# A change to a kernel

A Trainium2 kernel in raw Bass. Each change is traced through the code before it is run; then its result is given, and at the end why.

## The inputs

The reference program's inputs, by name, type and shape:

~~~text
x: float32 [6250, 128]
src: int32 [106250]
dst: int32 [106250]
edge_attr_64: float32 [106250, 64]
edge_weight: float32 [106250]
L0_gnn_We1: float32 [64, 128]
L0_gnn_be1: float32 [128]
L0_gnn_We2: float32 [128, 128]
L0_gnn_be2: float32 [128]
L0_gnn_Wt: float32 [1, 128]
L0_gnn_bt: float32 [128]
L0_gnn_Wn1: float32 [256, 128]
L0_gnn_bn1: float32 [128]
L0_gnn_Wn2: float32 [128, 128]
L0_gnn_bn2: float32 [128]
~~~

## The kernel

This version passes the check below. Parts that the changes do not touch are left out, as marked.

~~~python
from contextlib import ExitStack
import concourse.bass as bass
from concourse import mybir
ALU = mybir.AluOpType
ACT = mybir.ActivationFunctionType
AX_X = mybir.AxisListType.X
F32 = mybir.dt.float32
BF16 = mybir.dt.bfloat16
I32 = mybir.dt.int32
DVE_ENGINE = mybir.EngineType.DVE
PE_ENGINE = mybir.EngineType.PE
ACT_ENGINE = mybir.EngineType.Activation
# ... lines 13 to 15 left out
GE = TILES * P
# ... lines 17 to 27 left out
PAIR = 2
PE2 = PAIR * GE
EF_LAG, MSG_LAG, H_LAG, SUM_LAG, ADD_LAG, SUPER_LAG = 1, 2, 3, 3, 4, 6
# ... lines 31 to 43 left out
def gnn_kernel(nc, x, src, dst, edge_attr, edge_weight, We1, be1, We2, be2, Wt, bt, Wn1, bn1, Wn2, bn2, out):
# ... lines 45 to 49 left out
    PAIRS = G // PAIR
    BODY = 4
# ... lines 52 to 70 left out
    with ExitStack() as ctx:
# ... lines 72 to 84 left out
        be1_c, be2_c, wt_c, bt_c = (sb(n, [P, 1]) for n in ("be1_c", "be2_c", "wt_c", "bt_c"))
# ... lines 86 to 111 left out
        h1 = sb("h1", [P, 2, PE2])
# ... lines 113 to 123 left out
        table_sb = ([h1[:, b // 2, b % 2 * GE:(b % 2 + 1) * GE] for b in range(RING)] + [tw[:, 0, 0:GE]]
# ... lines 125 to 131 left out
        psH = psum("psH", [P, 2, GE])
        psT = psum("psT", [P, PAIR * 2 * P])
        psS = psum("psS", [P, 512])
# ... lines 135 to 143 left out
        end_banks = [psT[:, 0:C], psE[:, 1, 0:C], psH[:, 0, 0:C], psH[:, 1, 0:C]]
        ids_banks = [[psH[:, 0, :], psH[:, 1, :]], [psM[:, 0, :], psM[:, 1, :]]]
# ... lines 146 to 173 left out
        eaT_ps, eaT_ready, h1_ps, h1_ready, tw_ready = (
            sem(n) for n in ("eaT_ps", "eaT_ready", "h1_ps", "h1_ready", "tw_ready"))
        ef_ps, efw_ready, msg_ps, pre_ready, h_ready = (
            sem(n) for n in ("ef_ps", "efw_ready", "msg_ps", "pre_ready", "h_ready"))
        onehot_ready, hits_ready, last_counted = (sem(n) for n in ("onehot_ready", "hits_ready", "last_counted"))
        sum_ps, sums_ready, acc_added, y_copied = (
            sem(n) for n in ("sum_ps", "sums_ready", "acc_added", "y_copied"))
# ... lines 181 to 213 left out
        def wait(eng, semaphore, value):
            if not (isinstance(value, int) and value <= 0):
# ... lines 216 to 219 left out
        def live(i, k, lag):
            return not isinstance(i, int) or 0 <= i * BODY + k - lag < PAIRS
        def upto(n):
            return min(n, PAIRS) if isinstance(n, int) else n
        def super_at(i, k):
            return i * 2 + (k - SUPER_LAG) // 2
        def super_live(i, k):
            return k % 2 == 0 and (not isinstance(i, int) or 0 <= super_at(i, k) < SUPERS)
# ... lines 228 to 321 left out
        loads_act = [(we1[0:F, :], We1), (we1[F:2 * F, :], We1), (be1_c[:, :], be1.rearrange(col, a=1)),
# ... lines 323 to 412 left out
        def _(pool):
# ... lines 414 to 432 left out
            for p in range(RAW // PAIR, PAIRS):
                if p >= RAW // PAIR + BODY:
                    pool.wait_ge(pre_ready, added_for(p))
                    pool.nop(nofuse=True)
                for q in range(PAIR):
                    for t in range(TILES):
                        if p in FETCHED + ACT_FETCHED and q * TILES + t == PAIR * TILES - 1:
                            continue
                        if p < PAIRS - 1:
                            landed = landing(p, 0 if q * TILES + t < PART[0] else 1)[0]
                        else:
                            landed = last_gather_in[0 if q == 0 else 1 + t]
                        gather_rows(rows_of(p)[:, q, t * C:(t + 1) * C], table,
                                    src_e[:, p * PAIR + q, t:t + 1], landed,
                                    32 if p in FETCHED + ACT_FETCHED and q * TILES + t == PAIR * TILES - 2 else 16)
        @block.scalar
        def _(act):
            for to, of in loads_first:
                act.dma_start(to, of).then_inc(wn1_in, 16)
            for to, of in loads_act:
                act.dma_start(to, of).then_inc(weights_in, 16)
            act.wait_ge(zero_ready, 2)
            nc.scalar.activation(shift[:, 0:1], zero_c[:, :], ACT.Sigmoid).then_inc(full.y_done, 1)
            def zero_counts(b):
                at = slice(b * ZERO, min(N + W, (b + 1) * ZERO))
                nc.scalar.activation(counts[:, at], zero_c[:, :].to_broadcast([P, at.stop - at.start]), ACT.Copy)\
                    .then_inc(tables_zero, 1)
            for b, (rows, n) in enumerate(JOBS):
                act.wait_ge(xT_ps, b + 1)
                wait(act, table_ps, b - (RING - 1))
                nc.scalar.activation(xT[:, b % RING, 0:n, 0:rows],
                                     xT_banks[b % 2].rearrange("p (t n) -> p t n", t=BT)[:, 0:n, 0:rows],
                                     ACT.Copy).then_inc(xT_ready, 1)
                if b < len(BLOCKS):
                    zero_counts(b)
            act.wait_ge(weights_in, 16 * N_WEIGHTS)
            blocks = count_blocks(act, "act_blocks")
            act_staged = count_blocks(act, "act_staged")
            def copy_sums(g, k):
                act.wait_ge(sum_ps, g + 1)
                nc.scalar.activation(found[:, k % BODY, :, 0, :], pair_sums, ACT.Copy).then_inc(sums_ready, 1)
            def place_rows(p):
                act.wait_ge(pre_ready, p - (BODY - 1))
                to = rows_of(p)[:, PAIR - 1, (TILES - 1) * C:TILES * C]
                if p in FETCHED:
                    f = FETCHED.index(p)
                    act.wait_ge(rows_in[f % 2], (f // 2 + 1) * (16 * P))
                    nc.scalar.activation(to, fetched[:, f % 2, :], ACT.Copy).then_inc(placed, 1)
                else:
                    f = ACT_FETCHED.index(p)
                    act.wait_ge(act_rows_in[f % 2], (f // 2 + 1) * (16 * P))
                    nc.scalar.activation(to, act_fetched[:, f % 2, :], ACT.Copy).then_inc(act_placed, 1)
            def fetch_rows(s):
                f = sum(s >= begin for begin in ACT_BEGIN) - 1
                if f < 0:
                    return
                at, each = s - ACT_BEGIN[f], ACT_PARTS[f][0]
                if at * each >= P:
                    return
                if f == 0 and at == 0:
                    act.wait_ge(src_in, 48)
                    wait_table(act)
                if at == 0 and f > 1:
                    act.wait_ge(act_placed, f - 1)
                parts = range(at * each, min((at + 1) * each, P))
                rows = numbers_of(ACT_ENGINE, ACT_FETCHED[f], parts)
                for part, row in zip(parts, rows):
                    act.dma_start(act_fetched[part:part + 1, f % 2, :], table[bass.ds(row, 1), :])\
                        .then_inc(act_rows_in[f % 2], 16)
            def relu(at):
                return nc.scalar.activation(at, at, ACT.Relu)
            def last_step(at):
                copy_sums(PAIRS - 2, PAIRS - 2)
                act.wait_ge(last_pre, 1)
                relu(h[:, at, :]).then_inc(last_h, 1)
                for t in range(TILES):
                    act.wait_ge(last_pre, 2 + t)
                    relu(h[:, at + 1, t * C:(t + 1) * C]).then_inc(last_h, 1)
            def copy_raw(n):
                act.wait_ge(raw_xT_ps, n + 1)
                nc.scalar.activation(raw_xT, raw_bank, ACT.Copy).then_inc(raw_xT_ready, 1)
            def step(i, k):
                s = i * BODY + k
                if s >= PAIRS + 2:
                    if s == PAIRS + 2:
# ... lines 518 to 537 stand in the diff
                if s == 0:
                    act.wait_ge(table_out[0], 16 * RING)
                    relu_h1(s)
                if s == 1:
                    act.wait_ge(table_out[1], 16 * RING)
                if live(i, k, 0):
                    if s < BODY:
                        for n in ([], [0], [1], [2, 3])[s]:
                            weigh(n)
# ... lines 547 to 553 stand in the diff
            def weigh(s):
                act.wait_ge(ew_in[s % BODY], s // BODY * 16 + 16)
                wait(act, efw_ready, s - 1)
                of = ew[s // 2 % 2][:, s % 2 * PAIR:(s % 2 + 1) * PAIR, :]
                to = tw[:, s % 2, :]
                if s < RAW // PAIR:
                    to = to.rearrange("c (o q i p) -> c q o i p", o=2, q=PAIR, i=2)
                    of = of.rearrange("c q (p i o) -> c q o i p", i=2, o=2)
                    parts = [(to[:, q, :, :, :], of[:, q, :, :, :]) for q in range(PAIR)]
                else:
                    parts = [(to.rearrange("c (o m p) -> c o m p", o=2, p=P),
                              of.rearrange("c q (i o p) -> c o (q i) p", i=2, o=2))]
                for to, of in parts:
                    made = nc.scalar.activation(to, of, ACT.Sigmoid, bias=bt_c[:, :], scale=wt_c[:, :])
                made.then_inc(tw_ready, 1)
            def relu_h1(s):
                act.wait_ge(h1_ps, s + 1)
                nc.scalar.activation(h1[:, s % 2, :], psH[:, :, :].rearrange("p r e -> p (r e)"), ACT.Relu,
                                     bias=be1_c[:, :]).then_inc(h1_ready, 1)
            def copy_tiles(t):
                nc.scalar.activation(y_rows[:, t:t + 2, :].rearrange("p t c -> p (t c)"), y_ps, ACT.Copy)\
                    .then_inc(y_copied, 1)
            def make_rows(room, b, tiles):
                act.wait_ge(room.shift_ready, b + 1)
                act.nop(nofuse=True)
                for t in tiles:
                    nc.scalar.activation(room.x_at(b, t, 1).rearrange("p a c -> p (a c)"), room.y[:, t, :],
                                         ACT.Identity, bias=shift[:, t:t + 1], scale=rstd[:, t:t + 1])\
                        .then_inc(room.y_done, 1)
            def make_block(b):
                make_rows(full, b, range(BT))
                store_block(b)
            def store_block(b):
                act.wait_ge(full.y_done, b * BT + (BT + full.free))
                act.dma_start(out_blocks[:, bass.ds(b, 1), :], x_sb[:, bass.ds(b, 1), :]).then_inc(y_out, 16)
            def stage(b):
                for to, of in ((staged_counts, counts), (staged_sums, sums)):
                    nc.scalar.activation(to.rearrange("c (t p) -> c t p", t=BT),
                                         of[:, bass.ds(b * BN, BN)].rearrange("c (p t) -> c t p", t=BT), ACT.Copy)\
                        .then_inc(staged, 1)
            def stage_half(b):
                nc.scalar.activation(staged_sums.rearrange("c (t p) -> c t p", t=BT)[:, BT // 2:BT, :],
                                     sums[:, bass.ds(b * BN, BN)].rearrange("c (p t) -> c t p", t=BT)[:, BT // 2:BT, :],
                                     ACT.Copy).then_inc(end_staged, 1)
            def finish(i, k):
                if k == STAGE and 1 <= i <= TURNS:
                    low["before"] = low.get("now")
                if k == STAGE and 1 <= i < TURNS:
                    act.wait_ge(acc_added, (i * BODY - ADD_LAG + 1) * PAIR)
                    low["now"] = lowest_of(ACT_ENGINE, i)
                    finish_one(act, act_staged, low["now"], stage, True)
                if k == ROWS_AT and 2 <= i <= TURNS:
                    finish_one(act, blocks, low["before"], make_block, True)
            low = {}
            straight_line(act, step, finish)
            b = act.snap(blocks, min_val=0, max_val=FULL)
            with act.If(b < FULL):
                b = act.snap(blocks, min_val=0, max_val=FULL - 1)
                nc.scalar.activation(eps_root[:, :], eps_c[:, :], ACT.Sqrt)
                act.wait_ge(acc_added, G)
                stage_half(b)
                act.wait_ge(full.moments_ready, b * BT + BT)
                act.nop(nofuse=True)
                nc.scalar.activation(half[:, :], mean_var[:, :, 1], ACT.Sqrt, bias=eps_c[:, :],
                                     scale=ROOT_BY * ROOT_BY).then_inc(end_root, 1)
                make_rows(full, b, range(BT // 2))
                store_block(b)
                with act.If(b < FULL - 1):
                    with act.Fori(b + 1, FULL) as b:
                        make_block(b)
            act.wait_ge(y_out, 16 * (FULL + 1))
        @block.tensor
        def _(pe):
            def transpose_ids(a, b):
                rows = ids_f[0:ROWS[b], a, b, :].rearrange("g (j p) -> g j p", j=TILES)
                for q, j in enumerate(ORDER):
                    mm = nc.tensor.transpose(ids_banks[a][b][:, q * P:q * P + ROWS[b]], rows[:, j, :],
                                             ident[0:ROWS[b], 0:ROWS[b]])
                if a == 1 and b == 0:
                    rows = ids_f[0:RAW, a, b, :].rearrange("g (p j) -> g j p", j=TILES)
# ... lines 634 to 677 left out
            def more_windows(m, s, k, wide):
                with pe.If(wide >= W):
                    wait(pe, efw_ready, upto(s - EF_LAG))
                    if isinstance(m, int) and m == SUPERS - 1:
                        pe.wait_ge(last_h, 1 + TILES)
                    else:
                        pe.wait_ge(h_ready, s - (SUPER_LAG - 2))
                    for q in range(SG):
                        lo, hi = span_of(PE_ENGINE, m * SG + q)
                        with pe.If(hi - lo >= W):
                            with pe.Fori(lo + W, hi + 1, W):
                                pe.reg_add(windows, windows, 1)
                                n = pe.snap(windows, min_val=1)
                                pe.wait_ge(more_onehot, n)
                                for t in range(TILES):
                                    mm = nc.tensor.matmul(psE[:, 0, 0:W],
                                                          h[:, super_place(k) + q, t * C:(t + 1) * C],
                                                          onehot_more[:, t, :], start=(t == 0), stop=(t == TILES - 1))
                                mm.then_inc(more_sum, 1)
                                pe.wait_ge(more_added, n)
            def multiply_tile(rows, room, at, bank):
                nc.tensor.matmul(bank, room.sums[:, at], wn2[:, :], start=True, stop=False)
                return nc.tensor.matmul(bank, room.counts[:, at], bn2_all[:, :], start=False, stop=True)
            def node_tiles(b, t):
                if t == 0:
                    pe.wait_ge(staged, b * 2 + 2)
                    pe.nop(nofuse=True)
                for q in range(2):
                    mm = multiply_tile(P, full, slice((t + q) * P, (t + q + 1) * P), y_ps[:, q * C:(q + 1) * C])
                if t + 2 == BT:
                    mm.then_inc(full.y_ps, 1)
            def add_up_both(to, k, q, t):
                hot = onehot[:, (k - SUM_LAG) % 2, :, 0:W].rearrange("p (a t) w -> p t a w", a=PAIR)[:, t, :, :]
                return nc.tensor.matmul(to, h[:, (k - SUM_LAG) % BODY * PAIR + q, t * C:(t + 1) * C], hot,
                                        start=(t == 0), stop=(t == TILES - 1))
            def step(i, k):
                s = i * BODY + k
                if checked[PE_ENGINE] and super_live(i, k):
                    more_windows(super_at(i, k), s, k, widest_of(PE_ENGINE, super_at(i, k)))
                raw = isinstance(i, int) and i == 0
                if k == TILE and not (isinstance(i, int) and not 1 <= i < TURNS):
                    low["now"] = lowest_of(PE_ENGINE, i)
                if raw and k == 3:
                    raw_product(3)
                    pe.wait_ge(late_in, 32)
                if live(i, k, 0):
                    wait(pe, eaT_ready, s)
                    pe.wait_ge(ea_in[k], i * 16 + 16)
                    for q in range(PAIR):
                        for a in range(2):
                            mm = nc.tensor.transpose(psT[:, (q * 2 + a) * P:(q * 2 + a + 1) * P],
                                                     ea[k // 2][:, k % 2 * PAIR + q, a * P:(a + 1) * P], ident[:, :])
                    mm.then_inc(eaT_ps, 1)
                if raw and k < 3:
                    raw_transposes(k)
                if raw and k == 0:
                    pe.wait_ge(dst_moved, 2)
                    pe.wait_ge(table_ready, len(JOBS) - 1)
                    for r in range(2):
                        transpose_ids(1, r)
                late_sums = isinstance(i, int) and s in (SUM_LAG, PAIRS + 1)
                if not late_sums:
                    sums_step(i, k, s)
                if live(i, k, MSG_LAG):
                    g = s - MSG_LAG
                    if isinstance(i, int) and g == PAIRS - 1:
                        pe.wait_ge(pre_ready, PAIRS - 1)
                    if raw and k == MSG_LAG:
                        pe.wait_ge(dst_e_ready, 2)
                    pe.wait_ge(efw_ready, g + 1)
                    for q in range(PAIR):
                        for t in range(TILES):
                            at = t // 2 * (PAIR * 2) + q * 2 + t % 2
                            of = slice(at * P, (at + 1) * P)
                            mm = nc.tensor.matmul(psM[:, q, t * P:(t + 1) * P], efw[:, (k - MSG_LAG) % 2, of],
                                                  wn1[:, 1, :], start=True, stop=True)
                    mm.then_inc(msg_ps, 1)
                if raw and k == SUM_LAG:
                    pe.wait_ge(raw_ready, RAW - RAW_BEFORE)
                if late_sums:
                    sums_step(i, k, s)
# ... lines 759 to 766 stand in the diff
                        mm = nc.tensor.matmul(psH[:, a, :], we1[a * F:(a + 1) * F, :],
                                              eaT[a * F:(a + 1) * F, k % 2, :], start=True, stop=True)
                    mm.then_inc(h1_ps, 1)
                if raw and k in (0, 2):
                    raw_product(k)
                if live(i, k, EF_LAG):
# ... lines 773 to 780 stand in the diff
                    mm.then_inc(ef_ps, 1)
                if raw and k == 1:
                    raw_product(1)
                if raw and k == 2:
                    raw_transposes(3)
# ... lines 786 to 791 stand in the diff
                    g = s - SUM_LAG
                    if isinstance(i, int) and g == PAIRS - 1:
                        sum_last(k)
                    else:
                        for q in range(PAIR):
                            for t in range(TILES):
                                mm = add_up_both(sums_at[q], k, q, t)
                        mm.then_inc(sum_ps, 1)
            def sum_last(k):
                if not checked[PE_ENGINE]:
                    multiply_counts()
                pe.wait_ge(sums_ready, PAIRS - 1)
                for q in range(PAIR):
                    for t in range(TILES):
                        pe.wait_ge(last_h, 1 if q == 0 else 2 + t)
                        mm = add_up_both(last_banks[q], k, q, t)
                    mm.then_inc(sum_ps, 1)
            def multiply_counts():
                pe.wait_ge(last_counted, 2 * PAIR)
                nc.tensor.matmul(last.bank[0:LAST, 0:C], counts[:, FULL * BN:N], bn2_all[:, :], start=True, stop=False)
                b = pe.snap(blocks, min_val=0, max_val=FULL)
                with pe.If(b < FULL):
                    b = pe.snap(blocks, min_val=0, max_val=FULL - 1)
                    pe.wait_ge(staged, b * 2 + 1)
                    pe.nop(nofuse=True)
                    for t in range(BT):
                        nc.tensor.matmul(end_banks[t], staged_counts[:, t * P:(t + 1) * P], bn2_all[:, :],
                                         start=True, stop=False)
            def follow_gathers(s, part):
                p = s - MSG_LAG
                if isinstance(p, int) and RAW // PAIR <= p < PAIRS - 1:
                    landed, count = landing(p, part)
                    pe.wait_ge(landed, count)
            def raw_transposes(n):
                pe.wait_ge(raw_in[RAW_BEFORE + n], 16 * TILES)
                wait(pe, raw_ready, n)
                for q in range(TILES):
                    mm = nc.tensor.transpose(raw_bank[:, q * P:(q + 1) * P],
                                             raw_rows[RAW_BEFORE + n][:, q * C:(q + 1) * C], ident[:, :])
                mm.then_inc(raw_xT_ps, 1)
            def raw_product(n):
                pe.wait_ge(raw_xT_ready, n + 1)
                for q in range(TILES):
                    mm = nc.tensor.matmul(raw_bank[:, q * P:(q + 1) * P], raw_xT[:, q * P:(q + 1) * P],
                                          wn1[:, 0, :], start=True, stop=True)
                mm.then_inc(raw_ps, 1)
            def finish(i, k):
                pass
            def finish_all(b):
                pe.wait_ge(staged, b * 2 + 2)
                pe.nop(nofuse=True)
                for q in range(BT):
                    at = slice(q * P, (q + 1) * P)
                    mm = multiply_tile(P, full, at, full.bank[:, at])
                mm.then_inc(full.y_ps, 1)
            def end():
                if checked[PE_ENGINE]:
                    multiply_counts()
                pe.wait_ge(last_pre, 1 + TILES)
                pe.wait_ge(acc_added, G)
                nc.tensor.matmul(last.bank[0:LAST, 0:C], sums[:, FULL * BN:N], wn2[:, :], start=False, stop=True)\
                    .then_inc(last.y_ps, 1)
                b = pe.snap(blocks, min_val=0, max_val=FULL)
                with pe.If(b < FULL):
                    b = pe.snap(blocks, min_val=0, max_val=FULL - 1)
                    pe.wait_ge(staged, b * 2 + 2)
                    pe.nop(nofuse=True)
                    for t in range(BT):
                        if t == BT // 2:
                            pe.wait_ge(end_staged, 1)
                        nc.tensor.matmul(end_banks[t], staged_sums[:, t * P:(t + 1) * P], wn2[:, :],
                                         start=False, stop=True).then_inc(end_ps if t < BT - 1 else full.y_ps, 1)
                    with pe.If(b < FULL - 1):
                        with pe.Fori(b + 1, FULL) as b:
                            finish_all(b)
            low = {}
            main_loop(pe, PE_ENGINE, step, finish, end, {})
        @block.vector
        def _(dve):
            def cast(a, rows, b, done):
# ... lines 872 to 883 left out
            def add_bias(to, bank):
                rows, n = to.shape[0], to.shape[1] // C
                return nc.vector.tensor_tensor(
                    tiled(to), tiled(bank[0:rows, 0:n * C]),
                    bn1_all[0:rows, :].rearrange("p (a c) -> p a c", a=1).to_broadcast([rows, n, C]), ALU.add)
# ... lines 889 to 930 left out
                    for r in range(2):
                        nc.vector.tensor_copy(span_i[0:ROWS[r], r, :], span_f[0:ROWS[r], r, :]).then_inc(span_ready, 1)
                        move_ids(r)
                    dve.wait_ge(dst_shifted, 2)
                    nc.vector.memset(ids_f[0:1, 1, 0, 0:SHARED], -1.0).then_inc(dst_moved, 2)
            nc.vector.memset(sums[:, :], 0.0).then_inc(tables_zero, 1)
            nc.vector.memset(mean_var[:, :, :], 1.0).then_inc(mean_var_ready, 1)
            dve.wait_ge(wn1_in, 32)
            for b in range(len(JOBS)):
                add_bias_of(b)
                ids_part(b)
            dve.wait_ge(window_ids_ready, 2)
            dve.wait_ge(weights_in, 16 * N_WEIGHTS)
            dve.wait_ge(tables_zero, 1 + len(BLOCKS))
            windows = dve.alloc_register("dve_windows")
            dve.reg_mov(windows, 0)
            wide_groups = dve.alloc_register("dve_wide_groups")
            dve.reg_mov(wide_groups, 0)
            def dst_of(g):
                return dst_e[:, bass.ds(g, 1), :].rearrange("p a t -> p (a t)")
            def find_hits(to, dst_at):
                tiles = to.shape[1]
                return nc.vector.tensor_tensor(
                    to, window_ids[:, :].rearrange("p (a w) -> p a w", a=1).to_broadcast([P, tiles, W]),
                    dst_at.rearrange("p (t a) -> p t a", a=1).to_broadcast([P, tiles, W]), ALU.is_equal)
            def add_tiles(to, hot):
                return nc.vector.tensor_reduce(to, hot.rearrange("p t w -> p w t"), AX_X, ALU.add)
            def add_at(to, lo, what):
                at = to[:, bass.ds(lo, W)]
                return nc.vector.tensor_tensor(at, at, what, ALU.add)
            def add_found(lo, place, q):
                at = acc[:, :, bass.ds(lo, W)]
                return nc.vector.tensor_tensor(at, at, found[:, place, q, :, :], ALU.add)
            def more_windows(m, s, wide):
                with dve.If(wide >= W):
                    dve.wait_ge(acc_added, upto(s - ADD_LAG) * PAIR)
                    if isinstance(s, int) and s > PAIRS + 1:
                        dve.wait_ge(last_counted, 2 * PAIR)
                    for q in range(SG):
                        lo, hi = span_of(DVE_ENGINE, m * SG + q)
                        with dve.If(hi - lo >= W):
                            dve.reg_add(wide_groups, wide_groups, 1)
                            nc.vector.tensor_scalar(dst_more[:, :], dst_of(m * SG + q), -float(W), None, ALU.add)\
                                .then_inc(more_first, 1)
                            dve.wait_ge(more_first, dve.snap(wide_groups, min_val=1))
                            dve.nop(nofuse=True)
                            with dve.Fori(lo + W, hi + 1, W) as at:
                                dve.reg_add(windows, windows, 1)
                                n = dve.snap(windows, min_val=1)
                                find_hits(onehot_more[:, :, :], dst_more[:, :]).then_inc(more_onehot, 1)
                                dve.wait_ge(more_onehot, n)
                                nc.vector.tensor_scalar(dst_more[:, :], dst_more[:, :], -float(W), None, ALU.add)\
                                    .then_inc(more_moved, 1)
                                add_tiles(hits_more[:, :], onehot_more[:, :, :]).then_inc(more_hits, 1)
                                dve.wait_ge(more_hits, n)
                                add_at(counts, at, hits_more[:, :]).then_inc(more_counted, 1)
                                dve.wait_ge(more_sum, n)
                                add_at(sums, at, psE[:, 0, 0:W]).then_inc(more_added, 1)
                                dve.wait_ge(more_moved, n)
                                dve.wait_ge(more_counted, n)
                                dve.wait_ge(more_added, n)
            ahead = {}
            def make_pre(to, of, rows):
                return nc.vector.tensor_tensor(to, of, rows, ALU.add)
            def hot(g, k, q):
                dst = dst_of(g * PAIR + q)
                for t in range(TILES):
                    made = nc.vector.tensor_scalar(
                        onehot[:, (k - MSG_LAG) % 2, q * TILES + t, :].rearrange("p (a b) -> p a b", b=IDS),
                        split_ids[:, :, 0:IDS], dst[:, t:t + 1], None, ALU.is_equal)
                made.then_inc(onehot_ready, 1)
            def hits(g, k):
                dve.wait_ge(onehot_ready, (g + 1) * PAIR)
                nc.vector.tensor_reduce(
                    found[:, (k - MSG_LAG) % BODY, :, 1, :],
                    onehot[:, (k - MSG_LAG) % 2, :, 0:W].rearrange("p (q t) w -> p q w t", q=PAIR), AX_X, ALU.add)\
                    .then_inc(hits_ready, 1)
            def second_layer(g, k):
                dve.wait_ge(ef_ps, g + 1)
                nc.vector.scalar_tensor_tensor(efw[:, (k - EF_LAG) % 2, :],
# ... lines 1011 to 1020 stand in the diff
                dve.wait_ge(msg_ps, g + 1)
                if isinstance(g, int) and g < RAW // PAIR:
                    rows = raw_pairs[g]
                    if g < RAW_BEFORE // PAIR:
                        dve.wait_ge(table_ready, len(BLOCKS) + (g + 1) * PAIR)
                    else:
                        dve.wait_ge(raw_ready, (g + 1) * PAIR - RAW_BEFORE)
                else:
                    slot = (place - len(SPARE)) % BODY * PAIR
                    rows = rows_of(g) if isinstance(g, int) else gathered[:, slot:slot + PAIR, :]
                    for part in range(2):
                        landed, count = (landing(g, part) if isinstance(g, int)
# ... lines 1033 to 1038 stand in the diff
                    add_raw_bias(s)
                if checked[DVE_ENGINE] and super_live(i, k):
                    more_windows(super_at(i, k), s, widest_of(DVE_ENGINE, super_at(i, k)))
                    if isinstance(i, int) and super_at(i, k) == SUPERS - 1:
                        stage_first_counts()
                if isinstance(i, int) and s > PAIRS:
                    last_step(s)
                    return
                if live(i, k, ADD_LAG):
                    g = s - ADD_LAG
                    lows = ahead.pop(k) if k in ahead else least_of(DVE_ENGINE, g * PAIR)
                    dve.wait_ge(sums_ready, g + 1)
                    wait(dve, acc_added, g * PAIR)
                    add_found(lows[0], (k - ADD_LAG) % BODY, 0).then_inc(acc_added, 1)
                if live(i, k, MSG_LAG):
                    g = s - MSG_LAG
                    if isinstance(g, int) and g == 0:
                        dve.wait_ge(dst_e_ready, 2)
                    hot(g, k, 0)
                if live(i, k, ADD_LAG):
                    g = s - ADD_LAG
                    dve.wait_ge(acc_added, g * PAIR + 1)
                    add_found(lows[1], (k - ADD_LAG) % BODY, 1).then_inc(acc_added, 1)
                if live(i, k, MSG_LAG):
                    hot(s - MSG_LAG, k, 1)
                    hits(s - MSG_LAG, k)
                if isinstance(i, int) and s == PAIRS:
                    dve.wait_ge(sum_ps, PAIRS - 2)
                    for q in range(PAIR):
                        hot(PAIRS - 1, k + 1, q)
                    hits(PAIRS - 1, k + 1)
                    for n in range(PAIRS - 3, PAIRS):
                        last_lows[n] = least_of(DVE_ENGINE, n * PAIR)
                    second_layer(PAIRS - 1, k)
                    pre(PAIRS - 2, i, k)
                    return
                if isinstance(i, int) and s == 0:
                    for r in range(2):
# ... lines 1077 to 1084 stand in the diff
                    add_raw_bias(2)
                if live(i, k, EF_LAG):
                    if isinstance(i, int) and s < ADD_LAG:
                        dve.wait_ge(tw_ready, s - EF_LAG + 1)
                    second_layer(s - EF_LAG, k)
                if isinstance(i, int) and s == 1:
                    add_raw_bias(1)
                    find_lowest()
                if k < BODY - 1 and live(i, k + 1, ADD_LAG):
                    ahead[k + 1] = least_of(DVE_ENGINE, (s + 1 - ADD_LAG) * PAIR)
            last_lows = {}
            def last_step(s):
                at = (PAIRS - 1) % BODY * PAIR
                if s == PAIRS + 1:
                    g = s - ADD_LAG
                    dve.wait_ge(sums_ready, g + 1)
                    for q in range(PAIR):
                        dve.wait_ge(acc_added, g * PAIR + q)
                        add_found(last_lows[g][q], g % BODY, q).then_inc(acc_added, 1)
                    dve.wait_ge(hits_ready, PAIRS)
                    for n in range(2 * PAIR):
                        if n == 0:
                            dve.wait_ge(acc_added, (g + 1) * PAIR)
                        else:
                            dve.wait_ge(last_counted, n)
                        g, q = PAIRS - 2 + n // PAIR, n % PAIR
                        add_at(counts, last_lows[g][q], found[:, g % BODY, q, 1, :]).then_inc(last_counted, 1)
                    if not checked[DVE_ENGINE]:
                        stage_first_counts()
                    dve.wait_ge(msg_ps, PAIRS)
                    dve.wait_ge(last_gather_in[0], 16 * TILES)
                    make_pre(h[:, at, :], psM[:, 0, :], rows_of(PAIRS - 1)[:, 0, :]).then_inc(last_pre, 1)
                    for t in range(TILES // 2):
                        pre_tile(at + 1, t)
                if s == PAIRS + 2:
                    dve.wait_ge(sums_ready, PAIRS - 1)
                    for q in range(PAIR):
                        add_sums(PAIRS - 2, q, found[:, (PAIRS - 2) % BODY, q, 0, :])
                    for t in range(TILES // 2, TILES):
                        pre_tile(at + 1, t)
                if s == PAIRS + 3:
                    for q in range(PAIR):
                        dve.wait_ge(sum_ps, PAIRS + q)
                        add_sums(PAIRS - 1, q, last_sums[q])
            def add_sums(g, q, of):
                dve.wait_ge(acc_added, g * PAIR + q)
                add_at(sums, last_lows[g][q], of).then_inc(acc_added, 1)
            def pre_tile(at, t):
                of = slice(t * C, (t + 1) * C)
                dve.wait_ge(last_gather_in[1 + t], 16)
                make_pre(h[:, at, of], psM[:, 1, of], rows_of(PAIRS - 1)[:, 1, of]).then_inc(last_pre, 1)
            def add_raw_bias(n):
                dve.wait_ge(raw_ps, n + 1)
                add_bias(raw_rows[RAW_BEFORE + n], raw_bank).then_inc(raw_ready, 1)
            blocks = count_blocks(dve, "dve_blocks")
            def stage_one(b, to, of):
                nc.vector.tensor_copy(to.rearrange("c (t p) -> c t p", t=BT),
                                      of[:, bass.ds(b * BN, BN)].rearrange("c (p t) -> c t p", t=BT))\
                    .then_inc(staged, 1)
            def stage(b):
                stage_one(b, staged_counts, counts)
                stage_one(b, staged_sums, sums)
            def stage_first_counts():
                b = dve.snap(blocks, min_val=0, max_val=FULL)
                with dve.If(b < FULL):
                    dve.wait_ge(last_counted, 2 * PAIR)
                    dve.nop(nofuse=True)
                    stage_one(dve.snap(blocks, min_val=0, max_val=FULL - 1), staged_counts, counts)
            def make_y(room, b, n, product):
                nc.vector.scalar_tensor_tensor(room.y, room.x_at(b, 0, n), 2.0, product,
                                               ALU.mult, ALU.add).then_inc(room.y_ready, 1)
                dve.wait_ge(room.y_ready, b + 1)
                dve.nop(nofuse=True)
                for t in range(n):
                    nc.vector.bn_stats(room.stats[:, t, :], room.y[:, t, :]).then_inc(room.stats_ready, 1)
            def moments(room, b, n):
                dve.wait_ge(room.stats_ready, b * n + n)
                dve.nop(nofuse=True)
                for t in range(n):
                    nc.vector.bn_aggr(mean_var[0:room.rows, room.at, :][:, t, :], room.stats[:, t, :])\
                        .then_inc(room.moments_ready, 1)
                dve.wait_ge(room.moments_ready, b * n + n)
            def start_scale(room, b, at):
                nc.vector.tensor_scalar(var[0:room.rows, at], mean_var[0:room.rows, at, 1], EPS, None, ALU.add)\
# ... lines 1169 to 1173 left out
                nc.vector.tensor_scalar(rstd[0:room.rows, at].bitcast(I32), bits[0:room.rows, at], -1.0,
                                        float(NEWTON_START), ALU.mult, ALU.add).then_inc(room.rstd_step, 1)
            def newton(room, b, at, n):
# ... lines 1177 to 1183 left out
                nc.vector.scalar_tensor_tensor(own, to, 1.5, own, ALU.add, ALU.mult).then_inc(room.rstd_step, 1)
# ... lines 1185 to 1193 left out
            def end_scale(b):
                nc.vector.tensor_scalar(var[:, :], mean_var[:, :, 1], EPS, None, ALU.add).then_inc(end_step, 1)
# ... lines 1196 to 1203 left out
                nc.vector.scalar_tensor_tensor(half[:, :], half[:, :], -10.0 / 3.0, half[:, :], ALU.add, ALU.mult)\
                    .then_inc(end_step, 1)
                dve.wait_ge(end_step, 5)
                nc.vector.scalar_tensor_tensor(rstd[:, :], half[:, :], 5.0, rstd[:, :], ALU.add, ALU.mult)\
                    .then_inc(full.rstd_step, RSTD_STEPS)
                find_shift(full, b, slice(0, BT + 1))
            def make_row(room, b, t):
                nc.vector.tensor_scalar(room.x_at(b, t, 1), room.y[:, t:t + 1, :],
                                        rstd[0:room.rows, room.at][:, t:t + 1], shift[0:room.rows, room.at][:, t:t + 1],
                                        ALU.mult, ALU.add).then_inc(room.y_done, 1)
# ... lines 1214 to 1221 left out
            def finish(i, k):
                if k == SCALE and not (isinstance(i, int) and not 2 <= i <= TURNS):
                    finish_one(dve, blocks, lowest_of(DVE_ENGINE, i - 1), block_scale, True)
                if k == STAGE and not (isinstance(i, int) and not 1 <= i < TURNS):
                    low["now"] = lowest_of(DVE_ENGINE, i)
                if k == Y and not (isinstance(i, int) and not 1 <= i < TURNS):
# ... lines 1228 to 1232 left out
            def end_tile(b, t):
                return nc.vector.scalar_tensor_tensor(full.y[:, t:t + 1, :], full.x_at(b, t, 1), 2.0,
                                                      tiled(end_banks[t]), ALU.mult, ALU.add)
# ... lines 1236 to 1306 left out
~~~

## The check

Each version is built for the chip and then run in the instruction-level simulator with its race detector on. The run must end, and the outputs must be finite and agree with the reference within bounds. A version can fail by a data race, a semaphore race, a deadlock, NaN or inf, wrong values, a read of memory that it has not written, or a refusal by the build. The simulator fills memory that was never written with NaN and refuses most reads of bytes that still belong to an earlier tile. The race detector takes semaphore waits and drains, with what follows from them, as order. Queue order serves between TensorE's matmuls and transposes, except in the row-tile case below; on another engine it does not order a compute instruction's write after an earlier compute instruction's read, whatever the distance. It also counts as data races, when nothing orders them, two engines on one PSUM bank and 32-partition quadrant, reads included; two matmuls from different row tiles of one tiling mode into one bank and quadrant; and two Pool instructions in which different Q7 cores both read or both write the same 16 partitions, the cores being counted from each operand's start partition. A wait on an engine's compute instruction covers its earlier compute instructions. Most reads of SBUF or PSUM bytes last written under another tensor's name are refused, padding included.

## Change 1, to the kernel above

~~~diff
--- before.py
+++ after.py
@@ -518,20 +518,15 @@
                         last_step((PAIRS - 1) % BODY * PAIR)
                     return
                 if live(i, k, ADD_LAG):
-                    copy_sums(s - ADD_LAG, k - ADD_LAG)
+                    act.wait_ge(sum_ps, s - ADD_LAG + 1)
                 if TILE < k <= TILE + BT // 2 and 1 <= i < TURNS:
                     finish_one(act, blocks, low["now"], lambda b: copy_tiles((k - TILE - 1) * 2), False)
-                if live(i, k, H_LAG):
-                    g = s - H_LAG
-                    at = g % BODY * PAIR
-                    act.wait_ge(pre_ready, g + 1)
-                    relu(h[:, at:at + PAIR, :].rearrange("p q e -> p (q e)")).then_inc(h_ready, 1)
+                if live(i, k, ADD_LAG):
+                    copy_sums(s - ADD_LAG, k - ADD_LAG)
                 if s - 1 in FETCHED + ACT_FETCHED:
                     place_rows(s - 1)
                 if live(i, k, 0):
                     act.wait_ge(eaT_ps, s + 1)
-                    if s > BODY:
-                        act.wait_ge(h1_ps, s - 1)
                     nc.scalar.activation(eaT[:, k % 2, :], psT[:, :], ACT.Copy).then_inc(eaT_ready, 1)
                 if s < RAW - RAW_BEFORE - 1:
                     copy_raw(s)
@@ -547,7 +542,7 @@
                     else:
                         weigh(s)
                         fetch_rows(s)
-                    if 0 < s < BODY:
+                    if s:
                         relu_h1(s)
                 if s == RAW - RAW_BEFORE - 2:
                     copy_raw(s + 1)
@@ -759,8 +754,6 @@
                 if live(i, k, 0):
                     follow_gathers(s, 0)
                     pe.wait_ge(eaT_ready, s + 1)
-                    if not raw:
-                        pe.wait_ge(h1_ready, s)
                     if raw and k == 0:
                         pe.wait_ge(src_e_ready, 2)
                     for a in range(2):
@@ -773,8 +766,8 @@
                     if raw and k == EF_LAG:
                         pe.wait_ge(table_ready, len(JOBS))
                         pe.wait_ge(h1_ready, 1)
-                    if not raw:
-                        pe.wait_ge(h1_ready, s - EF_LAG + 1)
+                    if isinstance(i, int) and s - EF_LAG == PAIRS - 1:
+                        pe.wait_ge(h1_ready, PAIRS)
                     for r in range(2):
                         mm = nc.tensor.matmul(psE[:, r, :], we2[:, :], h1[:, (k - EF_LAG) % 2, r * GE:(r + 1) * GE],
                                               start=True, stop=True)
@@ -786,6 +779,8 @@
             def sums_step(i, k, s):
                 if live(i, k, SUM_LAG) and not (isinstance(i, int) and s - SUM_LAG == PAIRS - 1):
                     pe.wait_ge(h_ready, s - SUM_LAG + 1)
+                    if not (isinstance(i, int) and s == SUM_LAG):
+                        pe.wait_ge(sums_ready, s - SUM_LAG)
                 if TILE <= k < TILE + BT // 2 and not (isinstance(i, int) and not 1 <= i < TURNS):
                     finish_one(pe, blocks, low["now"], lambda b: node_tiles(b, (k - TILE) * 2), k > TILE)
                 if live(i, k, SUM_LAG):
@@ -1011,10 +1006,6 @@
                                                psE[:, :, :].rearrange("p r e -> p (r e)"), be2_c[:, :],
                                                tw[:, (k - EF_LAG) % 2, :], ALU.add, ALU.mult)\
                     .then_inc(efw_ready, 1)
-            def first_layer(g, k):
-                dve.wait_ge(h1_ps, g + 1)
-                nc.vector.tensor_scalar(h1[:, k % 2, :], psH[:, :, :].rearrange("p r e -> p (r e)"), be1_c[:, :], 0.0,
-                                        ALU.add, ALU.max).then_inc(h1_ready, 1)
             def pre(g, i, k):
                 place = (k - MSG_LAG) % BODY
                 at = slice(place * PAIR, (place + 1) * PAIR)
@@ -1033,6 +1024,9 @@
                                          else (gather_in[slot // PAIR][part], (i - 1) * (16 * PART[part])))
                         dve.wait_ge(landed, count)
                 make_pre(h[:, at, :], psM[:, :, :], rows).then_inc(pre_ready, 1)
+                dve.wait_ge(pre_ready, g + 1)
+                to = h[:, at, :].rearrange("p q e -> p (q e)")
+                nc.vector.tensor_scalar(to, to, 0.0, None, ALU.max).then_inc(h_ready, 1)
             def step(i, k):
                 s = i * BODY + k
                 if isinstance(i, int) and s == RAW - RAW_BEFORE - 1:
@@ -1077,8 +1071,6 @@
                         dve.wait_ge(dst_ps, 1 + r)
                         spread(dst_e, 1, r, dst_e_ready)
                     add_raw_bias(0)
-                if live(i, k, 0) and not (isinstance(i, int) and s < BODY):
-                    first_layer(s, k)
                 if live(i, k, MSG_LAG):
                     pre(s - MSG_LAG, i, k)
                 if isinstance(i, int) and s == 2:
~~~

### Trace

1. Hunks in diff order.
   - ACT `step`, top: waits `sum_ps`, runs `copy_tiles`, then `copy_sums`. The relu of `h` (wait `pre_ready`, increment `h_ready`) goes, and so does the wait on `h1_ps` before the `eaT` copy.
   - ACT `step`, later: `relu_h1(s)` runs for every live s, not only s < 4. It reads `psH`, writes `h1[:, s % 2, :]`, increments `h1_ready`.
   - PE h1 matmul: the wait `h1_ready >= s` before writing `psH` goes.
   - PE EF matmul: the wait `h1_ready` remains only for the last pair.
   - PE `sums_step`: adds the wait `sums_ready >= s - 3`.
   - DVE: `first_layer` and its call go (wait `h1_ps`, increment `h1_ready`). `pre` gains a wait on `pre_ready` and an in-place max on `h`, incrementing `h_ready`.

2. `eaT` reuse. The copy at ACT step s writes `eaT[:, k % 2, :]`, last read by h1 matmul s-2. Does the removed wait leave this open? At s=5, ACT has run `relu_h1(4)` in step 4, which did `act.wait_ge(h1_ps, 5)`. That exceeds the former `h1_ps >= 4`. At s=1 the matmul has no predecessor in that slot. Closed by `act.wait_ge(h1_ps, s + 1)` inside `relu_h1`.

3. `psH` reuse. PE at step s=9 overwrites `psH`; ACT `relu_h1(8)` must have read it. PE does `pe.wait_ge(eaT_ready, s + 1)`, value 10. Increment 10 is the `eaT` copy of ACT step 9, later on ACT than `relu_h1(8)`. By the check's rule, a wait on an engine's compute instruction covers its earlier compute instructions. The bank conflict that the Trainium skill's PSUM page warns of is therefore excluded too.

4. `h1` slots.
   - EF at step s reads `h1[(k-1) % 2]`, pair s-1. With live lag 0, the same `eaT_ready >= s + 1` covers `relu_h1(s-1)`. At s=PAIRS no h1 step runs, and `pe.wait_ge(h1_ready, PAIRS)` takes over; its last increment is `relu_h1(PAIRS-1)`.
   - For overwriting, `relu_h1(s)` reuses the slot of pair s-2, read by EF at PE step s-1. `h1_ps >= s+1` comes from a later TensorE instruction, and the same page states that matmuls complete in program order.
   - The `table_sb` alias of `h1` is still held by the `table_out` wait at s=0.
   - ACT is driven by `straight_line`, and `1 <= i < TURNS` there has no symbolic guard, so i is treated as an integer and `s % 2` and `if s:` resolve.

5. New DVE relu of `h`. `make_pre(...)` increments `pre_ready` to g+1; `dve.wait_ge(pre_ready, g + 1)` then precedes the max. The VectorE page warns that same-engine read-after-write needs a semaphore; it has one. `tensor_scalar` with an immediate, None and one op is used elsewhere on this engine, and SBUF to SBUF in place covers identical addresses. Result is max(h, 0), equal to ACT Relu.

6. Reuse of `h` slots. `pre(g)` writes slot g % 4 at DVE step g+2. The reader was sum g-4 at PE step g-1, and `msg_ps >= g+1` comes from PE step g+2. The earlier DVE relu(g-4) must also be finished: PE needed `h_ready >= g-3` before that sum, so the chain closes.

7. Count of `h_ready`. `pre` runs for g=0..PAIRS-2 (g=PAIRS-2 at s=PAIRS; s > PAIRS goes to `last_step`), giving PAIRS-1. The largest wait in `sums_step` is s=PAIRS+1: PAIRS-1. The last pair uses `last_h`. `more_windows` wants s-4 for pairs up to s-5, also consistent. Each of `h_ready` and `h1_ready` now has one incrementing engine.

8. `psS` reuse and `y_ps`. Formerly `h_ready` from ACT implied that `copy_sums` and `copy_tiles` of ACT step s were over. Does PE still know that?
   - PE at step s now waits `sums_ready >= s-3`, which is `copy_sums(s-4)` at ACT step s.
   - In the new order `copy_tiles` stands before `copy_sums`, so the same wait covers it, and it stands ahead of `finish_one(pe, ...)` and the sums.
   - `copy_tiles` in step s still follows `act.wait_ge(sum_ps, s - 3)`, which covers the PE node tiles of step s-1.
   - s=3 needs no predecessor. At s=4 the value is 1, `copy_sums(0)`. At s=PAIRS+1 it is PAIRS-2. The last pair has `pe.wait_ge(sums_ready, PAIRS - 1)`.

9. ACT lost its `pre_ready` wait: which of its writes relied on DVE progress?
   - `found[g % 4, :, 0]` was read by `add_found(g-4)` at DVE step g. `copy_sums(g)` waits `sum_ps >= g+1`; PE sum g waited `h_ready >= g+1`, a DVE instruction of step g+2.
   - `tw` is held by `wait(act, efw_ready, s - 1)`.
   - `y_rows` is written after `sum_ps >= s-3`, implying DVE relu(s-4) at step s-2, the same reach as the old `pre_ready`.
   - `place_rows` has its own `pre_ready` wait.

10. DVE lost `h1_ps`: does anything lean on it?
   - `pre(p)` reads rows that ACT placed at step p+1, with no wait on `placed` printed in `pre`. DVE step s=p+2 has already waited `sums_ready >= s-3`, an ACT instruction of step p+2, later than `place_rows(p)`.
   - `tw` for `second_layer(s-1)` is covered by the same wait.
   - The `onehot` slot of pair s-4 is freed by `sums_ready`, which followed `sum_ps`.
   - `psM` overwriting at PE needs `pre(g-1)`. At s=3 the sums come late, but `efw_ready >= 2` is `second_layer(1)`, issued after the relu of `pre(0)` in DVE step 2. At s=PAIRS+1 `pre_ready >= PAIRS-1` is explicit.

11. Cycle check at middle step s. ACT first needs `sum_ps` from PE s-1, then `eaT_ps` from the beginning of PE s, then `efw_ready` from DVE s-1, then `h1_ps` from PE s. PE s before that needs `h_ready` from DVE s-1, `sums_ready` from the early part of ACT s, `eaT_ready` from the middle of ACT s. DVE s-1 needs `msg_ps` and `ef_ps` from PE s-1 and `sums_ready` from ACT s-1. Nothing returns to a later point, so no cycle. At s=PAIRS+1 PE waits for `copy_sums(PAIRS-3)`, which needs only PE step PAIRS.

12. End banks: `psH` and `psT` are reused by `multiply_counts` after PE passed `h1_ready >= PAIRS`, so the last ACT read is over. The waits of the left-out SP lines cannot be traced here.

13. Weighing: every removed wait has a replacement on a printed line. The riskiest access is PE writing `psS` and `y_ps` after ACT's copies, closed by `pe.wait_ge(sums_ready, s - SUM_LAG)` together with the moved `copy_sums`. The forecast is a pass, with the left-out waits as the remaining doubt.

Verdict before the run: it passes the check (chance of passing: 88 in 100).

### Result

The version passed the check. It also gave the right result on a Trainium2 chip.

## Why change 1 passed

A near version failed with a data race:

~~~text
PsumBankConflict: PSUM bank conflict (core 0): Activation READ(psS) and the earlier PE WRITE(psS) both use PSUM bank 3, partitions 0-31, and nothing orders them: the earlier instruction is PE instruction #246 and engine Activation is only synchronized with PE instructions through #234.
Prior Instruction I-25822 :  PE Matmult out=[dt.float32@psS_set+384:[[512, 128], [1, 128]]] in=[dt.float32@onehot_set+585:[[1040, 128], [260, 2], [1, 64]], dt.float32@h_set+1664:[[4096, 128], [1, 128]]] start_tensor_calc=False stop_tensor_calc=False tile_size=(128, 128) tile_position=(0, 0) 
[cut]
~~~

From that version to this one:

~~~diff
--- before.py
+++ after.py
@@ -519,7 +519,9 @@
                     return
                 if live(i, k, ADD_LAG):
-                    copy_sums(s - ADD_LAG, k - ADD_LAG)
+                    act.wait_ge(sum_ps, s - ADD_LAG + 1)
                 if TILE < k <= TILE + BT // 2 and 1 <= i < TURNS:
                     finish_one(act, blocks, low["now"], lambda b: copy_tiles((k - TILE - 1) * 2), False)
+                if live(i, k, ADD_LAG):
+                    copy_sums(s - ADD_LAG, k - ADD_LAG)
                 if s - 1 in FETCHED + ACT_FETCHED:
                     place_rows(s - 1)
@@ -778,4 +780,6 @@
                 if live(i, k, SUM_LAG) and not (isinstance(i, int) and s - SUM_LAG == PAIRS - 1):
                     pe.wait_ge(h_ready, s - SUM_LAG + 1)
+                    if not (isinstance(i, int) and s == SUM_LAG):
+                        pe.wait_ge(sums_ready, s - SUM_LAG)
                 if TILE <= k < TILE + BT // 2 and not (isinstance(i, int) and not 1 <= i < TURNS):
                     finish_one(pe, blocks, low["now"], lambda b: node_tiles(b, (k - TILE) * 2), k > TILE)
~~~

The weak place is `psS`. In the old kernel PE's `pe.wait_ge(h_ready, s - SUM_LAG + 1)` met an ACT increment that stood after `copy_sums` and `copy_tiles` of ACT step s, so it also meant that ACT had finished reading. With the relu on DVE, `h_ready` at s - 2 comes from DVE step s - 1. That step has only waited for `sums_ready` at s - 4, which is `copy_sums(s - 5)`. One copy is missing: before writing sum s - 3, PE needs `copy_sums(s - 4)`.

The near version has that gap. Its message sets a PE sum matmul, which reads `onehot` and `h`, against an ACT read of `psS` in bank 3, with ACT synchronized only through PE #234 and the write at #246. The reader's line is cut; it is likely `copy_sums` or `copy_tiles`.

Here `pe.wait_ge(sums_ready, s - SUM_LAG)` supplies the missing copy. Because `copy_sums` now follows `copy_tiles`, that one wait covers both reads. The added `act.wait_ge(sum_ps, s - ADD_LAG + 1)`, which stands where `copy_sums` stood, still puts `copy_tiles` after the node tiles of PE step s - 1.

The rule comes from the message and the check, and the Trainium skill's PSUM page agrees: two engines on one bank and quadrant must be ordered.

The trace in hindsight. Step 8 decided it: it named what the old `h_ready` had implied, and showed that the new wait and the moved `copy_sums` restore it. Its values recount: 1 at s=4, PAIRS-2 at s=PAIRS+1. One sentence of step 1 is inexact: the EF matmul's wait on `h1_ready` remains not only for the last pair but also as `pe.wait_ge(h1_ready, 1)` under `if raw and k == EF_LAG:`, which the change does not touch; nothing later rests on it. 

The result settles the cycle question of step 11 and, for the simulator's run, the waits that step 12 could not trace. Step 12 rested on left-out lines. Step 4 inferred integer `i` from the use of `straight_line`, whose body is left out. Step 8 took `y_ps` to need the same protection as `psS`, though its definition is not printed. The chip run also gave the right result.

To carry over. When an instruction that increments a semaphore moves to another engine, list the earlier reads on the old engine which that semaphore also covered, and check that each, PSUM bank reads above all, is still covered by a wait, new or existing, with the right count.
